# A change to a kernel

A Trainium2 kernel in Tile for eight cores. Each change is traced through the code before it is run; then its result is given, and at the end why.

## The inputs

From the reference program:

~~~python
kernel_name = 'mk_flamingo_gated_d1_seqx_r4_7792cc'
~~~

The reference program's inputs, by name, type and shape, before any split over the cores:

~~~text
x: bfloat16 [16, 128, 1024]
ctx_4096: bfloat16 [16, 128, 1024]
g_xattn: bfloat16 [1]
g_ffn: bfloat16 [1]
L0_xattn_Wq: bfloat16 [1024, 1024]
L0_xattn_Wk: bfloat16 [1024, 256]
L0_xattn_Wv: bfloat16 [1024, 256]
L0_xattn_Wo: bfloat16 [1024, 1024]
L0_ffn_W_gate: bfloat16 [2752, 1024]
L0_ffn_W_up: bfloat16 [2752, 1024]
L0_ffn_W_down: bfloat16 [1024, 2752]
~~~

## The kernel

This version passes the check below.

~~~python
from contextlib import ExitStack
from concourse import bass, mybir
from concourse.libnrt import (
    PhysicalAddress,
    get_dma_mask_from_physical,
    logical_to_physical_core_id,
)
BF = mybir.dt.bfloat16
F32 = mybir.dt.float32
AF = mybir.ActivationFunctionType
ALU = mybir.AluOpType
AX = mybir.AxisListType
ET = mybir.EngineType
GROUPS = [list(range(8))]
ALL8 = ("core_a", "core_b", "hbm")
FS = 344
ROWS = [128, 128, 88]
ORDER = [(0, 0, 0), (0, 0, 1), (1, 0, 0), (0, 1, 1), (0, 1, 0), (1, 0, 1), (1, 1, 0), (1, 1, 1)]
N_ARMS = 512
EPS = 1e-5
LAST = [(0, 0, [512]), (0, 512, [512]), (1, 0, [512]), (1, 512, [256]), (1, 768, [128, 128])]
def input_shard_spec():
    return {
        "x": (ALL8, None, None),
        "ctx_4096": (ALL8, None, None),
        "L0_ffn_W_gate": (ALL8, None),
        "L0_ffn_W_up": (ALL8, None),
        "L0_ffn_W_down": (ALL8, None),
    }
def kernel(tc, ins, outs):
    nc = tc.nc
    x, ctx = ins["x"], ins["ctx_4096"]
    wq, wk, wv, wo = (ins["L0_xattn_W" + c] for c in "qkvo")
    wg, wu, wd = (ins["L0_ffn_W_" + c] for c in ("gate", "up", "down"))
    out = outs[0]
    with (
        tc.sbuf_pool(name="big", bufs=1) as big,
        tc.sbuf_pool(name="small", bufs=1) as small,
        tc.sbuf_pool(name="rot", bufs=2) as rot,
        ExitStack() as stack,
    ):
        body(tc, nc, stack, big, small, rot, x, ctx, wq, wk, wv, wo, wg, wu, wd,
             ins["g_xattn"], ins["g_ffn"], out)
def body(tc, nc, stack, big, small, rot, x, ctx, wq, wk, wv, wo, wg, wu, wd, g1, g2, out):
    pe, dve, act, pool, sp = nc.tensor, nc.vector, nc.scalar, nc.gpsimd, nc.sync
    def at(shape, off, name, dt=BF):
        return big.tile(shape, dt, name=name, offset=off)
    OW = [0, 32768, 65536]
    ctx_s = at([128, 2, 1024], 69632, "ctx_s")
    ctxT = at([128, 8, 256], 73728, "ctxT")
    xn = at([128, 2, 1024], 77824, "xn")
    xnT = at([128, 8, 256], 81920, "xnT")
    wk_s = at([128, 8, 256], 88064, "wk_s")
    wv_s = at([128, 8, 256], 92160, "wv_s")
    wq_r = at([128, 8, 1024], 49152, "wq_r")
    wq_s = at([128, 8, 2, 4, 4, 32], 96256, "wq_s")
    wo_s = at([128, 8, 1024], 112640, "wo_s")
    ngu = [at([128, 2, -(-n // 32), 256], 135168 + 4096 * i, f"ngu{i}") for i, n in enumerate(ROWS)]
    ndm = at([128, 8, 256], 146432, "ndm")
    ndr = at([128, 8, 88], 150528, "ndr")
    sgu = [at([128, 16 * n], 151936 + 4096 * i, f"sgu{i}") for i, n in enumerate(ROWS)]
    sd = [at([128, 11, 128], 163456 + i * 2816, f"sd{i}") for i in range(2)]
    x_s = at([128, 2, 1024], 169088, "x_s")
    qT = at([128, 2, 2, 4, 128], 173184, "qT")
    kT = at([128, 2, 256], 177280, "kT")
    V = at([128, 2, 8, 34], 178304, "V")
    x1 = at([128, 2, 1024], 187648, "x1", F32)
    act.preload_act_table_set("natural_log_exp_and_others")
    gb = small.tile([128, 2], BF, name="gb")
    act.dma_start(out=gb[:, 0:1], in_=g1[None, :].to_broadcast([128, 1]))
    act.dma_start(out=gb[:, 1:2], in_=g2[None, :].to_broadcast([128, 1]))
    for b in range(2):
        sp.dma_start(out=x_s[:, b, :], in_=x[b])
    for b in range(2):
        sp.dma_start(out=ctx_s[:, b, :], in_=ctx[b])
    sp.dma_start(out=wk_s[:], in_=wk[:, :].rearrange("(k p) n -> p k n", p=128))
    wqv = wq[:, :].rearrange("(k p) n -> p k n", p=128)
    for i, ks in ((0, slice(0, 4)), (0, slice(4, 8)), (1, slice(0, 8))):
        sp.dma_start(out=wq_r[:, ks, i * 512:(i + 1) * 512], in_=wqv[:, ks, i * 512:(i + 1) * 512])
    sp.dma_start(out=wv_s[:], in_=wv[:, :].rearrange("(k p) n -> p k n", p=128))
    def starts(n):
        return [min(f, n - 32) for f in range(0, n, 32)]
    def load_share(i):
        f0, n = sum(ROWS[:i]), ROWS[i]
        for j, src in enumerate((wg, wu)):
            for q in range(4):
                rows = src[f0:f0 + n, 256 * q:256 * q + 256]
                if n % 32 == 0:
                    sp.dma_start(out=ngu[i][32 * q:32 * q + 32, j],
                                 in_=rows.rearrange("(c f) e -> f c e", f=32))
                    continue
                for c in range(-(-n // 32)):
                    sp.dma_start(out=ngu[i][32 * q:32 * q + 32, j, c, :],
                                 in_=rows[starts(n)[c]:starts(n)[c] + 32, :])
    load_share(0)
    sp.dma_start(out=wo_s[:], in_=wo[:, :].rearrange("(k p) n -> p k n", p=128))
    wdv = wd[:, :].rearrange("d (r f) -> d r f", f=FS)
    sp.dma_start(out=ndm[:], in_=wdv[:, :, 0:256])
    sp.dma_start(out=ndr[:], in_=wdv[:, :, 256:344])
    load_share(1)
    load_share(2)
    ident = small.tile([128, 128], BF, name="ident")
    pool.memset(ident[:], 0.0)
    pool.affine_select(out=ident[:], in_=ident[:], compare_op=ALU.not_equal, fill=1.0,
                       base=0, pattern=[[-1, 128]], channel_multiplier=1)
    eps = small.tile([128, 1], F32, name="eps")
    dve.memset(eps[:], EPS)
    dve.memset(V[:, :, :, 32:33], 1.0)
    mbuf = [small.tile([128, 4, 32], BF, name=f"mbuf{u}") for u in range(8)]
    for u in range(8):
        (pool if u > 1 else dve).memset(mbuf[u][:], 0.0)
    N = {}
    def stats(src, b, i, tag):
        if i == 0:
            N["st", tag, b] = rot.tile([128, 2, 6], F32, name="st" + tag)
        dve.bn_stats(out=N["st", tag, b][:, i, :], in_=src[:, b, i * 512:(i + 1) * 512])
    def rstd(b, tag):
        mv = N["mv", tag, b] = rot.tile([128, 2], F32, name="mv" + tag)
        dve.bn_aggr(out=mv[:], in_=N["st", tag, b][:].rearrange("p a c -> p (a c)"))
        rs = N["rs", tag, b] = rot.tile([128, 1], F32, name="rs" + tag)
        act.activation(out=rs[:], in_=mv[:, 1:2], func=AF.Ln, bias=eps[:])
        act.activation(out=rs[:], in_=rs[:], func=AF.Exp, scale=-0.5)
    def apply(src, dst, b, tag):
        dve.tensor_scalar(out=dst[:, b, :], in0=src[:, b, :], scalar1=N["mv", tag, b][:, 0:1],
                          scalar2=N["rs", tag, b][:], op0=ALU.subtract, op1=ALU.mult)
    def half_transposed(src, dst, b, c, copy):
        t = pt([128, 4, 128], BF)
        for k in range(4 * c, 4 * c + 4):
            cols = (src[:, b, :].rearrange("p (d k) -> p k d", k=8)[:, k, :] if src is x2n
                    else src[:, b, k * 128:(k + 1) * 128])
            pe.transpose(t[:, k % 4, :], cols, ident[:])
        copy(out=dst[:, 4 * c:4 * c + 4, b * 128:(b + 1) * 128], in_=t[:])
    def transposed(src, dst, b, copies=(dve.tensor_copy, act.copy)):
        for c, copy in enumerate(copies):
            half_transposed(src, dst, b, c, copy)
    attn = at([128, 2, 1024], 199936, "attn")
    attnT = at([128, 8, 256], 92160, "attnT")
    x2n = at([128, 2, 1024], 88064, "x2n")
    x2nT = at([128, 8, 256], 195840, "x2nT")
    tg = small.tile([128, 2], F32, name="tg")
    WGU = [at([128, 8, 2, 8, n], OW[i], f"WGU{i}") for i, n in enumerate(ROWS)]
    WD = [at([128, 8, 11, 128], (88064, 112640)[i], f"WD{i}") for i in range(2)]
    pp = stack.enter_context(tc.psum_pool(name="pp", bufs=2))
    pw = stack.enter_context(tc.psum_pool(name="pw", bufs=2))
    early = tc.psum_pool(name="early", bufs=4)
    pools = [early.__enter__()]
    def pt(shape, dt=F32):
        return pools[-1].tile(shape, dt, name="p")
    idle = small.tile([128, 512], BF, name="idle")
    dve.memset(idle[:], 0.0)
    def warm(n, t=None):
        t = t or pt([128, 512])
        for _ in range(n):
            pe.matmul(t[:], lhsT=idle[:, 0:128], rhs=idle[:], start=True, stop=True)
    with tc.manual_schedule(engines={ET.PE, ET.DVE, ET.Activation}):
        warm(8)
        sel = small.tile([128, 4, 128], BF, name="sel")
        sel1 = small.tile([128, 4], F32, name="sel1")
        dve.tensor_reduce(out=sel1[:], in_=ident[:].rearrange("p (h r) -> p r h", h=4)[:, 0:4, :],
                          axis=AX.X, op=ALU.add)
        dve.tensor_copy(out=sel[:], in_=sel1[:].unsqueeze(2).to_broadcast([128, 4, 128]))
        def k_proj(hq):
            t = pt([128, 256])
            for k in range(8):
                pe.matmul(t[:], lhsT=wk_s[:, k, hq * 128:(hq + 1) * 128], rhs=ctxT[:, k, :],
                          start=k == 0, stop=k == 7)
            act.copy(out=kT[:, hq, :], in_=t[:])
        def v_proj(b, hq):
            t = pt([128, 128])
            for k in range(8):
                pe.matmul(t[:], lhsT=ctxT[:, k, b * 128:(b + 1) * 128], rhs=wv_s[:, k, hq * 128:(hq + 1) * 128],
                          start=k == 0, stop=k == 7)
            act.copy(out=V[:, b, 4 * hq:4 * hq + 4, 0:32], in_=t[:].rearrange("p (h d) -> p h d", d=32))
        for b in range(2):
            stats(x_s, b, 0, "a")
            stats(x_s, b, 1, "a")
            if b:
                transposed(ctx_s, ctxT, 0)
            rstd(b, "a")
        apply(x_s, xn, 0, "a")
        transposed(ctx_s, ctxT, 1)
        apply(x_s, xn, 1, "a")
        transposed(xn, xnT, 0)
        k_proj(0)
        transposed(xn, xnT, 1)
        k_proj(1)
        def q_permute(hq, ks):
            src = wq_r[:, ks, hq * 512:(hq + 1) * 512].rearrange(
                "p k (h g d) -> p k h g d", h=4, g=4)
            for g in range(4):
                (dve if g < 2 else pool).tensor_copy(
                    out=wq_s[:, ks, hq, g, :, :], in_=src[:, :, :, g, :])
        def q_proj(hq, g):
            t = pt([128, 256])
            for k in range(8):
                pe.matmul(t[:], lhsT=wq_s[:, k, hq, g, :, :].rearrange("p h d -> p (h d)"),
                          rhs=xnT[:, k, :], start=k == 0, stop=k == 7)
                if k == 3:
                    yield
            (act.copy if g % 2 else dve.tensor_copy)(
                out=qT[:, hq, :, g, :], in_=t[:].rearrange("p (b q) -> p b q", b=2))
            yield
        def flip_gu(i, j):
            n = ROWS[i]
            rows = sgu[i][:, 0:16 * n].rearrange("p (j k f) -> p j k f", j=2, k=8)
            src = ngu[i][:, j].rearrange("p c (d k) -> p c k d", k=8)
            for c, f in enumerate(starts(n)):
                dve.transpose(out=rows[:, j, :, f:f + 32], in_=src[:, c, :, :])
        def d_columns(q):
            if q < 16:
                return ndm[:, q % 8, 128 * (q // 8):128 * (q // 8) + 128]
            c = (q - 16) * 128 if q < 21 else 576
            return ndr[:].rearrange("p r f -> p (r f)")[:, c:c + 128]
        def spread(qs):
            t = pt([128, 1024], BF)
            for n, q in enumerate(qs):
                pe.transpose(t[:, n * 128:(n + 1) * 128], d_columns(q), ident[:])
            for half in range(2):
                part = [q for q in qs if q // 11 == half]
                if part:
                    at0 = 128 * qs.index(part[0])
                    act.copy(out=sd[half][:, part[0] % 11:part[-1] % 11 + 1, :],
                             in_=t[:, at0:at0 + 128 * len(part)].rearrange("p (n c) -> p n c", c=128))
        def send_gu(*pieces):
            send([(WGU[i][:].rearrange("p r j k f -> p r (j k f)"), sgu[i][:, 0:16 * ROWS[i]])
                  for i in pieces])
        def send(pairs):
            views = [(d, s_) for d, s_ in pairs]
            with tc.collective(replica_groups=GROUPS, shared_outs=[d for d, _ in views],
                               sems=len(views)) as cc:
                incs = [cc.remote_dma_broadcast_einops(d, s_, remote_sem=cc.sems[n],
                                                       repeat="R p c -> S p R c")
                        for n, (d, s_) in enumerate(views)]
                for n, (d, _) in enumerate(views):
                    cc.wait_inc(cc.sems[n], incs[n], acquire=[d])
        ps_pool = tc.psum_pool(name="ps", bufs=2)
        if True:
            U = {}
            def parts(u):
                b, hq, p = ORDER[u]
                hs = [2 * p, 2 * p + 1]
                return b, hq, p, hs, [slice(32 * h, 32 * h + 32) for h in hs]
            def A(u):
                b, hq, p, hs, prs = parts(u)
                s = ps.tile([128, 2, 512], F32, name="s")
                for g in range(4):
                    for i, pr in enumerate(prs):
                        pe.matmul(s[:, i, g * 128:(g + 1) * 128], lhsT=qT[pr, hq, b, g, :],
                                  rhs=kT[pr, hq, b * 128:(b + 1) * 128],
                                  start=True, stop=True, tile_position=(pr.start, 0))
                U[u, "s"] = s
            def R(u):
                b, hq, p, hs, prs = parts(u)
                s = U[u, "s"]
                dve.tensor_reduce(out=mbuf[u][:, hs[0]:hs[0] + 2, 0:4],
                                  in_=s[:].rearrange("p h (g k) -> p h g k", g=4),
                                  axis=AX.X, op=ALU.max, negate=True)
            def B(u):
                mt = pt([128, 128], BF)
                pe.transpose(mt[:], mbuf[u][:].rearrange("p a c -> p (a c)"), ident[:])
                mT = rot.tile([128, 128], BF, name="mT")
                act.copy(out=mT[:], in_=mt[:])
                U[u, "m"] = mT
            def C(u):
                b, hq, p, hs, prs = parts(u)
                st_ = U[u, "st"] = ps.tile([128, 2, 512], F32, name="s")
                for i, pr in enumerate(prs):
                    pe.matmul(st_[:, i, :], lhsT=kT[pr, hq, b * 128:(b + 1) * 128],
                              rhs=qT[pr, hq, b, :, :].rearrange("p g q -> p (g q)"),
                              start=True, stop=False, tile_position=(pr.start, 0))
            def X(u):
                b, hq, p, hs, prs = parts(u)
                mT, st_ = U[u, "m"], U[u, "st"]
                for g in range(4):
                    for i, pr in enumerate(prs):
                        pe.matmul(st_[:, i, g * 128:(g + 1) * 128], lhsT=sel[pr, g, :],
                                  rhs=mT[pr, :], start=False, stop=g == 3,
                                  tile_position=(pr.start, 0))
                P = at([128, 2, 4, 128], 179392 + 2048 * (u % 4), f"P{u}")
                act.activation(out=P[:].rearrange("p h g q -> p h (g q)"), in_=st_[:],
                               func=AF.Exp, scale=32.0 ** -0.5)
                U[u, "P"] = P
            def O(u):
                if (u, "o") not in U:
                    U[u, "o"] = pt([128, 512])
                return U[u, "o"][:, 0:264].rearrange("p (e d) -> p e d", d=33)
            def H(u):
                O(u)
                warm(1, U[u, "o"])
            def D(u):
                b, hq, p, hs, prs = parts(u)
                P = U[u, "P"]
                o = O(u)
                for e in range(8):
                    pe.matmul(o[:, e, :], lhsT=P[:, e // 4, e % 4, :],
                              rhs=V[:, b, hq * 4 + hs[e // 4], 0:33], start=True, stop=True)
            def E(u):
                b, hq, p, hs, prs = parts(u)
                o = O(u)
                rc = rot.tile([128, 8], F32, name="rc")
                dve.reciprocal(out=rc[:], in_=o[:, :, 32])
                c0 = hq * 512 + p * 256
                dve.tensor_tensor(
                    out=attn[:, b, c0:c0 + 256].rearrange("p (e d) -> p e d", d=32),
                    in0=o[:, :, 0:32], in1=rc[:].unsqueeze(2).to_broadcast([128, 8, 32]),
                    op=ALU.mult)
            def wo_half(b, hf, t=None):
                t = pw.tile([128, 512], F32, name="w")[:] if t is None else t
                for k in range(8):
                    pe.matmul(t, lhsT=attnT[:, k, b * 128:(b + 1) * 128],
                              rhs=wo_s[:, k, hf * 512:(hf + 1) * 512], start=k == 0, stop=k == 7)
                    if k == 3:
                        yield
                sl = slice(hf * 512, (hf + 1) * 512)
                dve.scalar_tensor_tensor(out=x1[:, b, sl], in0=t, scalar=tg[:, 0:1],
                                         in1=x_s[:, b, sl], op0=ALU.mult, op1=ALU.add)
                yield
                stats(x1, b, hf, "b")
                yield
            def run(steps):
                for f in steps:
                    next(f)
            q1 = [q_proj(1, g) for g in range(4)]
            w0 = [wo_half(0, 0), wo_half(0, 1)]
            q0 = [q_proj(0, g) for g in range(4)]
            q_permute(0, slice(0, 4))
            run([q0[0], q0[1]])
            q_permute(0, slice(4, 8))
            run([q0[0], q0[1], q0[2], q0[2]])
            gf = small.tile([128, 2], F32, name="gf")
            dve.tensor_scalar(out=gf[:], in0=gb[:], scalar1=20.0, scalar2=-20.0, op0=ALU.min, op1=ALU.max)
            act.activation(out=gf[:], in_=gf[:], func=AF.Exp, scale=2.0)
            dve.tensor_scalar(out=gf[:], in0=gf[:], scalar1=1.0, scalar2=None, op0=ALU.add)
            dve.reciprocal(out=gf[:], in_=gf[:])
            dve.tensor_scalar(out=tg[:], in0=gf[:], scalar1=-2.0, scalar2=1.0, op0=ALU.mult, op1=ALU.add)
            run([q0[3], q0[3]])
            early.__exit__(None, None, None)
            pools.append(pp)
            ps = ps_pool.__enter__()
            q_permute(1, slice(0, 8))
            A(0)
            R(0)
            A(1)
            R(1)
            flip_gu(0, 0)
            flip_gu(0, 1)
            send_gu(0)
            run([q1[0], q1[0]])
            B(0)
            C(0)
            run([q1[1]])
            X(0)
            run([q1[1]])
            B(1)
            C(1)
            run([q1[2], q1[2]])
            fill = {
                1: lambda: (run([q1[3], q1[3]]), v_proj(0, 0)),
                2: lambda: (v_proj(0, 1), v_proj(1, 0)),
                3: lambda: (half_transposed(attn, attnT, 0, 0, act.copy), v_proj(1, 1)),
                4: lambda: run([w0[0]]),
                5: lambda: run([w0[1]]),
                6: lambda: (half_transposed(attn, attnT, 0, 1, act.copy), spread([0, 1, 2, 3, 4, 5])),
                7: lambda: (run([w0[0]]), half_transposed(attn, attnT, 1, 0, act.copy), run([w0[1]])),
            }
            for u in range(1, 8):
                if u < 7:
                    A(u + 1)
                    R(u + 1)
                X(u)
                fill[u]()
                if u < 7:
                    B(u + 1)
                D(u - 1)
                E(u - 1)
                if u < 7:
                    C(u + 1)
                if u == 4:
                    flip_gu(1, 0)
            run([w0[0], w0[1]])
            t1 = ps.tile([128, 2, 512], F32, name="s")
            w1 = [wo_half(1, hf, t1[:, hf, :]) for hf in range(2)]
            D(7)
            E(7)
            rstd(0, "b")
            apply(x1, x2n, 0, "b")
            run([w1[0]])
            half_transposed(attn, attnT, 1, 1, act.copy)
            run([w1[1], w1[0], w1[0]])
            half_transposed(x2n, x2nT, 0, 0, act.copy)
            half_transposed(x2n, x2nT, 0, 1, act.copy)
            run([w1[1], w1[1]])
            rstd(1, "b")
            apply(x1, x2n, 1, "b")
            flip_gu(1, 1)
            send_gu(1)
            ps_pool.__exit__(None, None, None)
        hT = at([128, 22, 256], 173184, "hT")
        pool.memset(hT[0:64, 21, :], 0.0)
        pf = stack.enter_context(tc.psum_pool(name="pf", bufs=4))
        def gate_up(t, lhs, cols):
            for gu in range(2):
                for k in range(8):
                    pe.matmul(t[:, gu, cols], lhsT=lhs(gu, k),
                              rhs=x2nT[:, k, cols], start=k == 0, stop=k == 7)
        def piece(i, q):
            return lambda gu, k: WGU[i][:, q, gu, k, :]
        def swish(t, j):
            gs = rot.tile([128, 256], BF, name="gs", bufs=3)
            act.activation(out=gs[:], in_=t[:, 0, :], func=AF.Silu)
            dve.tensor_tensor(out=hT[:, j, :], in0=gs[:], in1=t[:, 1, :], op=ALU.mult)
        first = [pf.tile([128, 2, 256], F32, name="f") for _ in range(4)]
        for q in range(4):
            gate_up(first[q], piece(0, q), slice(0, 128))
        spread(list(range(6, 12)))
        transposed(x2n, x2nT, 1)
        for q in range(4):
            gate_up(first[q], piece(0, q), slice(128, 256))
            swish(first[q], q)
            if q < 2:
                flip_gu(2, q)
        send_gu(2)
        WH = at([128, 8, 1408], 137216, "WH")
        def gather_rest(gu, ks):
            src = WGU[2][:, :, gu, ks, :].rearrange("p r k f -> p k r f")
            dve.tensor_copy(out=WH[:, ks, 640 * gu:640 * gu + 616].rearrange("p k (r f) -> p k r f", f=88),
                            in_=src[:, :, 0:7, :])
            dve.tensor_copy(out=WH[:, ks, 640 * gu + 616:640 * gu + 640], in_=src[:, :, 7, 0:24])
            dve.tensor_copy(out=WH[:, ks, 1280 + 64 * gu:1344 + 64 * gu], in_=src[:, :, 7, 24:88])
        for i in range(2):
            for q in range(0 if i else 4, 8):
                t = pf.tile([128, 2, 256], F32, name="f")
                gate_up(t, piece(i, q), slice(0, 256))
                swish(t, 8 * i + q)
                if i == 0 and q < 6:
                    spread(list(range(5 * q - 8, 5 * q - 3)))
                    if q == 5:
                        send([(WD[h][:].rearrange("p r j w -> p r (j w)"),
                               sd[h][:].rearrange("p j w -> p (j w)")) for h in range(2)])
                elif q > 3:
                    for gu in range(2):
                        gather_rest(gu, slice(2 * q - 8, 2 * q - 6))
        for q in range(5):
            t = pf.tile([128, 2, 256], F32, name="f")
            gate_up(t, lambda gu, k: WH[:, k, 640 * gu + 128 * q:640 * gu + 128 * q + 128], slice(0, 256))
            swish(t, 16 + q)
        t = pf.tile([128, 256], F32, name="f")
        for k in range(8):
            pe.matmul(t[:], lhsT=WH[:, k, 1280:1408], rhs=x2nT[:, k, :], start=k == 0, stop=k == 7)
        gs = rot.tile([128, 256], BF, name="gs", bufs=3)
        act.activation(out=gs[64:128, :], in_=t[0:64, :], func=AF.Silu)
        dve.tensor_tensor(out=hT[64:128, 21, :], in0=gs[64:128, :], in1=t[64:128, :], op=ALU.mult)
    outv = out[:, :, :].rearrange("(r b) p d -> b p r d", b=2)
    off, rv, ys = 0, [], []
    for n, (b, c0, widths) in enumerate(LAST):
        w = sum(widths)
        rv.append(at([128, 8, w], 16 * off, f"rv{n}"))
        ys.append(at([128, w], 169088 + 2 * off, f"y{n}"))
        off += w
    with tc.collective(replica_groups=GROUPS, shared_outs=[r[:] for r in rv],
                       sems=sum(len(ws) for _, _, ws in LAST)) as cc:
        sems = iter(cc.sems)
        for n, (b, c0, widths) in enumerate(LAST):
            lo, used = 0, []
            for w in widths:
                cols = slice(lo, lo + w)
                t = pt([128, w])
                c = c0 + lo
                for j in range(22):
                    pe.matmul(t[:], lhsT=hT[:, j, b * 128:(b + 1) * 128],
                              rhs=WD[j // 11][:, c // 128:(c + w) // 128, j % 11, :],
                              start=j == 0, stop=j == 21)
                dve.scalar_tensor_tensor(out=ys[n][:, cols], in0=t[:], scalar=tg[:, 1:2],
                                         in1=x1[:, b, c:c + w], op0=ALU.mult, op1=ALU.add)
                used.append(next(sems))
                lo += w
                store = outv[b][:, :, c0:c0 + lo] if lo == sum(widths) else None
                gather(tc, nc, cc, used, ys[n], rv[n], cols, store)
def lanes(arm, rank):
    base = arm.logical - arm.logical % 8
    src, to = (logical_to_physical_core_id(base + r, arm.node_id_4, trn_type="TRN2")
               for r in (rank, 0))
    return PhysicalAddress.from_phys(to), get_dma_mask_from_physical(src, to)
def gather(tc, nc, cc, sems, y, rv, cols, store):
    for arm in tc.SwitchCoreId([ET.Pool, ET.SP], n=N_ARMS):
        rank = arm.logical % 8
        if rank:
            pa, mask = lanes(arm, rank)
            cc.remote_dma(rv[:, rank, cols], y[:, cols], remote_sem=sems[-1], pid=pa.pnc,
                          routing_id=pa.rid, dma_engine_mask=mask)
        elif store is not None:
            cc.wait_entry_barrier(synchronizes=[rv[:]])
            nc.sync.dma_start(out=store[:, 0, :], in_=y[:])
            total = sum(lanes(arm, r)[1].bit_count() for r in range(1, 8))
            for sem in sems:
                cc.wait_inc(sem, total, acquire=[rv[:]])
            nc.sync.dma_start(out=store[:, 1:8, :], in_=rv[:, 1:8, :])
~~~

## The check

Each version is built for the chip and then run in the instruction-level simulator with its race detector on. The run must end, and the outputs must be finite and agree with the reference within bounds. A version can fail by a data race, a semaphore race, a deadlock, NaN or inf, wrong values, a read of memory that it has not written, or a refusal by the build. The simulator fills memory that was never written with NaN and refuses most reads of bytes that still belong to an earlier tile. Tile gives a tile its slot at its first write; tiles of one tag take their slots in the order in which the code first writes them, while other ready work may be reordered; a deadlock over slots is found when the kernel is built. The race detector takes semaphore waits and drains, with what follows from them, as order. Queue order serves between TensorE's matmuls and transposes, except in the row-tile case below; on another engine it does not order a compute instruction's write after an earlier compute instruction's read, whatever the distance. It also counts as data races, when nothing orders them, two engines on one PSUM bank and 32-partition quadrant, reads included; two matmuls from different row tiles of one tiling mode into one bank and quadrant; and two Pool instructions in which different Q7 cores both read or both write the same 16 partitions, the cores being counted from each operand's start partition. A wait on an engine's compute instruction covers its earlier compute instructions. Most reads of SBUF or PSUM bytes last written under another tensor's name are refused, padding included.

## Change 1, to the kernel above

~~~diff
--- before.py
+++ after.py
@@ -134,14 +134,14 @@
         for c, copy in enumerate(copies):
             half_transposed(src, dst, b, c, copy)
     attn = at([128, 2, 1024], 199936, "attn")
-    attnT = at([128, 8, 256], 92160, "attnT")
+    attnT = at([128, 8, 256], 69632, "attnT")
     x2n = at([128, 2, 1024], 88064, "x2n")
     x2nT = at([128, 8, 256], 195840, "x2nT")
     tg = small.tile([128, 2], F32, name="tg")
     WGU = [at([128, 8, 2, 8, n], OW[i], f"WGU{i}") for i, n in enumerate(ROWS)]
     WD = [at([128, 8, 11, 128], (88064, 112640)[i], f"WD{i}") for i in range(2)]
-    pp = stack.enter_context(tc.psum_pool(name="pp", bufs=2))
-    pw = stack.enter_context(tc.psum_pool(name="pw", bufs=2))
+    pp = stack.enter_context(tc.psum_pool(name="pp", bufs=3))
+    pw = stack.enter_context(tc.psum_pool(name="pw", bufs=1))
     early = tc.psum_pool(name="early", bufs=4)
     pools = [early.__enter__()]
     def pt(shape, dt=F32):
@@ -321,7 +321,6 @@
                 for f in steps:
                     next(f)
             q1 = [q_proj(1, g) for g in range(4)]
-            w0 = [wo_half(0, 0), wo_half(0, 1)]
             q0 = [q_proj(0, g) for g in range(4)]
             q_permute(0, slice(0, 4))
             run([q0[0], q0[1]])
@@ -340,58 +339,64 @@
             q_permute(1, slice(0, 8))
             A(0)
             R(0)
-            A(1)
-            R(1)
-            flip_gu(0, 0)
-            flip_gu(0, 1)
-            send_gu(0)
             run([q1[0], q1[0]])
-            B(0)
-            C(0)
-            run([q1[1]])
-            X(0)
-            run([q1[1]])
-            B(1)
-            C(1)
-            run([q1[2], q1[2]])
-            fill = {
-                1: lambda: (run([q1[3], q1[3]]), v_proj(0, 0)),
-                2: lambda: (v_proj(0, 1), v_proj(1, 0)),
-                3: lambda: (half_transposed(attn, attnT, 0, 0, act.copy), v_proj(1, 1)),
-                4: lambda: run([w0[0]]),
-                5: lambda: run([w0[1]]),
-                6: lambda: (half_transposed(attn, attnT, 0, 1, act.copy), spread([0, 1, 2, 3, 4, 5])),
-                7: lambda: (run([w0[0]]), half_transposed(attn, attnT, 1, 0, act.copy), run([w0[1]])),
-            }
-            for u in range(1, 8):
-                if u < 7:
-                    A(u + 1)
-                    R(u + 1)
-                X(u)
-                fill[u]()
-                if u < 7:
-                    B(u + 1)
-                D(u - 1)
-                E(u - 1)
-                if u < 7:
-                    C(u + 1)
-                if u == 4:
-                    flip_gu(1, 0)
-            run([w0[0], w0[1]])
-            t1 = ps.tile([128, 2, 512], F32, name="s")
-            w1 = [wo_half(1, hf, t1[:, hf, :]) for hf in range(2)]
-            D(7)
-            E(7)
+            wo_h = {(0, 0): wo_half(0, 0), (1, 1): wo_half(1, 1)}
+            def wo_step(*keys):
+                run([wo_h[k] for k in keys])
+            def last():
+                t = ps.tile([128, 2, 512], F32, name="s")
+                wo_h[0, 1], wo_h[1, 0] = wo_half(0, 1, t[:, 0, :]), wo_half(1, 0, t[:, 1, :])
+                wo_step((0, 0))
+                D(7)
+                E(7)
+                wo_step((0, 0), (0, 1))
+                half_transposed(attn, attnT, 1, 0, act.copy)
+                wo_step((0, 1), (0, 1))
+            def after(v):
+                if v == 0:
+                    run([q1[1], q1[1]])
+                    v_proj(0, 0)
+                    flip_gu(0, 0)
+                elif v == 1:
+                    run([q1[2], q1[2], q1[3], q1[3]])
+                    flip_gu(0, 1)
+                    send_gu(0)
+                elif v == 2:
+                    v_proj(1, 0)
+                elif v == 3:
+                    half_transposed(attn, attnT, 0, 0, act.copy)
+                    v_proj(0, 1)
+                elif v == 4:
+                    wo_step((0, 0))
+                elif v == 5:
+                    v_proj(1, 1)
+                    spread([0, 1, 2, 3, 4, 5])
+                elif v == 6:
+                    half_transposed(attn, attnT, 0, 1, act.copy)
+                    spread([6, 7, 8, 9])
+            for v in range(8):
+                B(v)
+                if v < 7:
+                    A(v + 1)
+                    R(v + 1)
+                C(v)
+                X(v)
+                after(v)
+                if v:
+                    D(v - 1)
+                    E(v - 1)
+            last()
             rstd(0, "b")
             apply(x1, x2n, 0, "b")
-            run([w1[0]])
+            wo_step((1, 0))
             half_transposed(attn, attnT, 1, 1, act.copy)
-            run([w1[1], w1[0], w1[0]])
+            wo_step((1, 1), (1, 0), (1, 0))
             half_transposed(x2n, x2nT, 0, 0, act.copy)
             half_transposed(x2n, x2nT, 0, 1, act.copy)
-            run([w1[1], w1[1]])
+            wo_step((1, 1), (1, 1))
             rstd(1, "b")
             apply(x1, x2n, 1, "b")
+            flip_gu(1, 0)
             flip_gu(1, 1)
             send_gu(1)
             ps_pool.__exit__(None, None, None)
@@ -412,7 +417,7 @@
         first = [pf.tile([128, 2, 256], F32, name="f") for _ in range(4)]
         for q in range(4):
             gate_up(first[q], piece(0, q), slice(0, 128))
-        spread(list(range(6, 12)))
+        spread(list(range(10, 16)))
         transposed(x2n, x2nT, 1)
         for q in range(4):
             gate_up(first[q], piece(0, q), slice(128, 256))
@@ -433,7 +438,7 @@
                 gate_up(t, piece(i, q), slice(0, 256))
                 swish(t, 8 * i + q)
                 if i == 0 and q < 6:
-                    spread(list(range(5 * q - 8, 5 * q - 3)))
+                    spread(list(range(3 * q + 4, 3 * q + 7)))
                     if q == 5:
                         send([(WD[h][:].rearrange("p r j w -> p r (j w)"),
                                sd[h][:].rearrange("p j w -> p (j w)")) for h in range(2)])
~~~

### Trace

1. The hunks, in order.
   - `attnT` moves from byte 92160 to 69632.
   - `pp` goes to 3 bufs and `pw` to 1.
   - The old `w0` list is dropped.
   - The unit loop is rebuilt as B(v), A(v+1), R(v+1), C(v), X(v), `after(v)`, D(v-1), E(v-1). It uses a `wo_h` dictionary and `last()`. `v_proj`, `flip_gu`, `send_gu(0)` and `spread` move.
   - `flip_gu(1, 0)` moves to the end, beside `flip_gu(1, 1)`.
   - Two later `spread` ranges change.

2. `attnT` bytes. The size is 8·256·2 = 4096, so it covers 69632..73728, exactly `ctx_s`. Does anything still read `ctx_s`? Its readers are `transposed(ctx_s, ctxT, 0)` and `(…, 1)`, both before the q projections. `attnT` is first written by an ACT copy in `after(3)`. That is a cross-engine WAR (PE read, ACT write), which Tile's access tracking turns into a wait. `ctxT` starts at 73728 and `wq_r` ends at 65536, so neither is touched.

3. The other overlap is `WGU2`, 65536 + 8·2·8·88·2 = 88064, which now covers `attnT`. `send_gu(2)` is traced after the last `attnT` read, which is k = 4..7 of `wo_half(1, 1)` in `wo_step((1, 1), (1, 1))`. Peers write `WGU2` only through the collective whose `shared_outs` names it, so its acquisition depends on that read as it does on `ctxT` and `xnT` in the same range.

4. Would the old address have failed here, and does the new one avoid that? `v_proj(0, 1)` now follows `half_transposed(attn, attnT, 0, 0)` and `v_proj(1, 1)` runs at v = 5. Both read `wv_s` at 92160..96256, which no longer shares bytes with `attnT`. The next tenant of those bytes is `WD[0]` (88064..110592), sent at q == 5. `x2n` covers 88064..92160, so it lies over `wk_s` only.

5. PSUM space. `pp` 3 + `pw` 1 + `early` 4 = 8 banks. After `early` exits, `ps` takes 2 tiles of 4 KiB, which is 4 banks, again 8. Later `pf` takes 4 in place of `ps`. This fits.

6. `ps` slots, with a and b the two slots. A(0) takes a and R(0) frees it. At v=0, A(1) takes b, R(1) reads it, and C(0) takes a; X(0) and its Exp free a. At v=1, A(2) takes b, R(2) follows, C(1) takes a. Middle trip v=4: A(5) waits R(4), C(4) waits the Exp of X(3), both earlier in program order. At v=7 only C(7) and X(7) run. In `last()`, `t` takes a free slot at its first write. No wait points forward.

7. Row tiles. p=0 uses rows 0 and 32, p=1 uses 64 and 96. Inside one unit, head i writes only bank i of the tile, and C and X use the same `pr.start`. Between units, can A(1) (rows 64/96) and C(0) (rows 0/32) meet in one bank? They hold different slots. A later tenant of a slot waits for the DVE or ACT reader, and that reader waited for the earlier matmuls. So reuse is ordered by semaphores, not by queue order.

8. `pp` slots. Every `pt` user in `pp` finishes before the next starts: `run([q1[1], q1[1]])` and the v=1 list consume both steps of each generator, and the o tile is created in D and read in E immediately after. No `pp` tile is held open across the loop.

9. `pw` has one slot. `wo_h[0, 0]` opens it at v=4 and its second step in `last()` reads it with `scalar_tensor_tensor`. `wo_h[1, 1]` opens it at `wo_step((1, 1), (1, 0), (1, 0))`, after that read. `wo_h[0, 1]` and `wo_h[1, 0]` use `t[:, 0, :]` and `t[:, 1, :]`. With `pw` at 1, the two holders never overlap.

10. Generator counts. (0,0): v=4, then two in `last()`, three in all. (0,1): three, all in `last()`. (1,0): one, then two. (1,1): one, then two. Three yields each, so no StopIteration. Statistics order: (0,0) gives hf 0 before (0,1) gives hf 1, so the `i == 0` allocation comes first, and `rstd(0, "b")` follows both. For b=1, (1,0) gives hf 0 before (1,1) gives hf 1, and `rstd(1, "b")` comes last.

11. Is `attn` complete when transposed? b=0 columns 0:512 come from units 0 and 1; E(1) is at v=2, and the transpose is in `after(3)`. b=0 columns 512:1024 come from units 3 and 4; E(4) is at v=5, and the transpose is in `after(6)`. b=1 first half comes from units 2 and 5, ready by v=6 and used in `last()`. b=1 second half needs units 6 and 7; E(7) precedes `half_transposed(attn, attnT, 1, 1, …)`. The first step of (0,0) at v=4 reads k 0..3, written at v=3. Its second step reads k 4..7, written at v=6. The first step of (1,0) reads the half transposed in `last()`, and its second step follows the (1,1) transpose.

12. `V` and `qT` before use. D(0) and D(1) need V(0,0), made in `after(0)`. D(2), at v=3, needs V(1,0), made at v=2. D(3), at v=4, needs V(0,1), made at v=3. D(6), at v=7, needs V(1,1), made at v=5. A(3) is the first hq=1 unit, at v=2; the four `q1` generators are finished by v=1. The `P` tile of u is written at v=u over that of u-4, whose D ran at v=u-3.

13. B(v) reads `mbuf[v]`, written by R(v) one trip earlier, or before the loop for v=0. `mT` has two bufs and is consumed by X(v) in the same trip. No instruction in the loop depends on a later one.

14. `spread` coverage: 0..5, 6..9, 10..15, then q=4 gives `range(16, 19)` and q=5 gives `range(19, 22)`. All 22 appear once. For 10..15, half 0 gets slot 10 from column 0, and half 1 gets 0:5 from column 128. 16..18 fill 5:8 and 19..21 fill 8:11. The largest group is 6·128 = 768 of 1024 columns. `WH` (137216..159744) covers `ndm`, `ndr` and `sgu1`. `gather_rest` begins at q=6, after the last spread; its overlap with the earlier `sgu1` send is a tracked dependency.

15. Flips. `flip_gu(0, 0)` and `(0, 1)` both precede `send_gu(0)` at v=1. `flip_gu(1, 0)` and `(1, 1)` both precede `send_gu(1)`, so the `sgu` tiles are fully written when sent. The first gate matmul reads `WGU0` much later, behind `acquire=[d]`. No new operand form or engine is introduced.

16. Weighing. No order, slot, byte or index fault was met. The riskiest new access is the ACT write of `attnT` over `ctx_s`, together with `WGU2` landing there later. The first is closed by the early `transposed(ctx_s, ctxT, 1)`, the second by `shared_outs` in `send_gu(2)`, traced after the last output projection. The single `pw` slot is closed by the second (0,0) step at the head of `last()`. The forecast is that the version passes.

Verdict before the run: it passes the check (chance of passing: 90 in 100).

### Result

The version passed the check.

## Why change 1 passed

A near version deadlocked:

~~~text
concourse.bass_interp.DeadlockException: Deadlock detected!
Tile attnT_208 (needed by I-611, InstTensorCopy from kernel.py::132) is waiting for a slot of tag 'offset=92160 bytes=4096 bufs=1 align_bytes=32' of pool 'big' (bufs=1); all of that tag's slots are held by wv_s_108.
If the tiles on a line above must be live at the same time, raise bufs= for their tag or give some of them another tag.
If tiles on the same bytes must be live at the same time, give one of them other bytes, for example with offset= or a larger ring window.
Core 0, ins I-621, InstTensorCopy from kernel.py::173 deadlocked waiting for instruction I-611, InstTensorCopy from kernel.py::132 to start in instruction I-621
[cut]
~~~

From that version to this one:

~~~diff
--- before.py
+++ after.py
@@ -135,5 +135,5 @@
             half_transposed(src, dst, b, c, copy)
     attn = at([128, 2, 1024], 199936, "attn")
-    attnT = at([128, 8, 256], 92160, "attnT")
+    attnT = at([128, 8, 256], 69632, "attnT")
     x2n = at([128, 2, 1024], 88064, "x2n")
     x2nT = at([128, 8, 256], 195840, "x2nT")
~~~

Tile gives `attnT` its bytes at its first write, and only after every read of the bytes' earlier tenant; PE, DVE and ACT keep the written order under `tc.manual_schedule`. The first write is the ACT copy of `half_transposed(attn, attnT, 0, 0, act.copy)` in `after(3)`. At 92160 the tenant is `wv_s`, still read by `v_proj(0, 1)` just after and by `v_proj(1, 1)` in `after(5)`. Before the latter, PE meets at v = 4 first `X(4)`, whose `mT` comes from the ACT copy of `B(4)`, queued behind the blocked copy, and then `wo_step((0, 0))`, which reads `attnT` itself. So the copy waits for PE matmuls that wait for the copy.

The near version's message names this: `attnT_208` needs the slot held by `wv_s_108`, and I-621, by line count the ACT copy of `v_proj`, waits for I-611 to start.

The starting kernel also wrote `attnT` over `wv_s` before a `v_proj(1, 1)`. There it was the last reader, in the same `fill[3]`, ahead of any PE read of `attnT`. Its PE matmuls needed nothing from the blocked copy and freed the bytes.

`attnT = at([128, 8, 256], 69632, "attnT")` shares bytes with `ctx_s` instead, whose last read, `transposed(ctx_s, ctxT, 1)`, lies before the q projections. `WGU[2]` takes those bytes later, through `send_gu(2)`, after the last output projection.

On a chip. No chip run of this version is shown, and a pass in the simulator leaves that open.

The trace in hindsight. The forecast was right. Step 4 decided it, together with step 2: it saw `v_proj(0, 1)` and `v_proj(1, 1)` reading `wv_s` after the first `attnT` write, and that 69632 avoids those bytes. It left its own question about the old address unanswered and never drew the PE–ACT cycle.

Step 14 is false in "covers `ndm`, `ndr` and `sgu1`": `WH` ends at 159744 and `sgu1` at 160128, so its last 384 bytes lie outside; `sgu0`, `ngu1` and `ngu2`, wholly inside, and the part of `ngu0` from 137216 on went unnamed.

The pass settles the build's view of slots and of the single `pw` bank, and the simulator's view of row tiles. No step rested on left-out lines.

To carry over. When reads of an old tile are moved past the first write of a tile on the same bytes, check under a fixed engine order whether those reads sit behind an instruction that needs the new tile, or that needs anything the writing engine does after that first write; if so, the build finds a slot deadlock.
